# A change to a kernel

A Trainium2 kernel in Tile. Each change is traced through the code before it is run; then its result is given, and at the end why.

## The kernel

This version passes the check below.

~~~python
from contextlib import ExitStack
import concourse.bass as bass
import concourse.tile as tile
from concourse import mybir
from concourse._compat import with_exitstack
from concourse.masks import make_identity
F32 = mybir.dt.float32
F16 = mybir.dt.float16
I32 = mybir.dt.int32
U32 = mybir.dt.uint32
AF = mybir.ActivationFunctionType
ALU = mybir.AluOpType
AX = mybir.AxisListType
P = 128
S = 512
D = 128
NH = 8
C = 64
NC = S // C
NJ = S // P
NQ = S - (C - 1)
HID = 512
NE = 8
HG = 4
TCK = dict(schedule_with_timeline_sim=True)
PR = {}
from contextlib import nullcontext
BG = 0
BUFS = {
    "hf": 1, "v": 7, "vs": 1, "xg": 1, "b4": 1, "we": 2, "hh": 1, "hl": 1, "th0": 1, "th1": 1, "th2": 1, "ga": 1, "xn": 1, "xf": 1,
    "t": 3, "s": 4, "eT": 4, "dT": 3, "e": 2, "d": 2, "wf": 2, "w2": 3, "prod": 1, "gt": 1, "gx": 1, "lr": 1,
}
SAME = {
    "fs": "th0", "f1": "th1", "fy": "th2", "fx": "ga", "ehh": "xh", "ehl": "xl", "eb": "hf",
}
PSUM = {"a": 1, "e": 1, "c": 2, "q": 2, "y": 2}
TAGS = {}
OFF = {
    "p0": 0.0, "pq": 0.1, "a0": 0.3, "a1": 0.5, "a2": 0.6, "pe": 0.8, "pd": 1.5, "px": 2.3, "b0": 2.9, "b1": 3.1, "b2": 3.2, "pv": 3.9,
    "ss": 4.3, "comb": 4.8,
    "pre": -2.0, "l0": 0.4, "l0step": 2.6, "ew": 2.0, "ewstep": 2.0, "slots": 19.5, "scat": 20.0, "scatstep": 0.25,
    "tile": 31.0, "tilestep": 0.6, "fin": 54.0, "finstep": 1.0,
}
@with_exitstack
def kernel_body(ctx: ExitStack, tc: tile.TileContext, a: dict, out: bass.AP, taps=None, stages=3):
    nc = tc.nc
    x_d = a["x"]
    NB = x_d.shape[0]
    G = NB * NJ
    NT = G + NE
    const = ctx.enter_context(tc.tile_pool(name="const", bufs=1))
    dram = ctx.enter_context(tc.tile_pool(name="dram", bufs=1, space=bass.MemoryType.DRAM))
    sm = ctx.enter_context(tc.tile_pool(name="sm", bufs=2))
    wk = ctx.enter_context(tc.tile_pool(name="wk", bufs=2))
    psum = {}
    for tag, n in PSUM.items():
        psum[tag] = ctx.enter_context(tc.tile_pool(name="ps_" + tag, bufs=n, space=bass.MemoryType.PSUM))
    def ps(tag, name):
        tag = TAGS.get(tag, tag)
        return psum[tag].tile([P, 512], F32, tag=tag, name=name)
    def W(tag, shape, dt, name):
        t = SAME.get(tag, tag)
        return wk.tile(shape, dt, tag=t, name=name, bufs=BUFS.get(t, 2))
    def pr(k):
        return tc.high_priority(PR[k]) if k in PR else nullcontext()
    def tap(name, ap):
        if taps is not None:
            taps(nc, name, ap)
    def mm(o, l, r, start, stop):
        nc.tensor.matmul(o, lhsT=l, rhs=r, start=start, stop=stop)
    def mm3(o, wh, wl, rh, rl, start, stop):
        mm(o, wh, rl, start, False)
        mm(o, wh, rh, False, False)
        mm(o, wl, rh, False, stop)
    def load(name, shape, src, pool=const, eng=None):
        t = pool.tile(shape, F32, tag=name, name=name)
        (eng or nc.sync).dma_start(t[:], src)
        return t
    def split_to(hi, lo, src, scale=1.0, hi_on=None, lo_on=None):
        if hi_on in (None, nc.scalar):
            nc.scalar.activation(hi, src, AF.Copy, scale=scale)
        else:
            hi_on.tensor_scalar(hi, src, scale, None, ALU.mult)
        if lo_on is nc.gpsimd:
            nc.gpsimd.tensor_tensor(lo, src, hi, ALU.subtract)
        else:
            nc.vector.scalar_tensor_tensor(lo, src, scale, hi, ALU.mult, ALU.subtract)
    def split(src, shape, name, pool=const, scale=1.0):
        hi = pool.tile(shape, F16, tag=name + "h", name=name + "h")
        lo = pool.tile(shape, F16, tag=name + "l", name=name + "l")
        split_to(hi[:], lo[:], src, scale)
        return hi, lo
    def rsqrt(dst, src, shape, name):
        t = sm.tile(shape, F32, tag="rq", name=f"rq{name}")
        nc.vector.tensor_scalar(t[:].bitcast(I32), src.bitcast(I32), 1, None, ALU.logical_shift_right)
        nc.vector.tensor_scalar(dst.bitcast(I32), t[:].bitcast(I32), -1, 0x5F3759DF, ALU.mult, ALU.add)
        for _ in range(3):
            nc.vector.tensor_tensor(t[:], dst, dst, ALU.mult)
            nc.vector.scalar_tensor_tensor(t[:], t[:], -0.5, src, ALU.mult, ALU.mult)
            nc.vector.scalar_tensor_tensor(dst, t[:], 1.5, dst, ALU.add, ALU.mult)
    tok = lambda v: v.rearrange("(j p) d -> p j d", p=P)
    ident = const.tile([P, P], F32, tag="ident", name="ident")
    make_identity(nc, ident)
    mhalf = const.tile([P, NJ], F32, tag="mhalf", name="mhalf")
    nc.gpsimd.memset(mhalf[:], -0.5)
    ones = const.tile([P, 1], F32, tag="ones", name="ones")
    nc.gpsimd.memset(ones[:], 1.0)
    ones2 = const.tile([2, P], F16, tag="ones2", name="ones2")
    nc.gpsimd.memset(ones2[:], 1.0)
    onesq = const.tile([P, P], F32, tag="onesq", name="onesq")
    nc.gpsimd.memset(onesq[:], 1.0)
    delta = const.tile([P, NH, NJ, NC], F32, tag="delta", name="delta")
    nc.gpsimd.memset(delta[:], 0.0)
    for i in range(NC):
        nc.gpsimd.memset(delta[(i % 2) * C : (i % 2 + 1) * C, :, i // 2, i], 1.0)
    zrow = const.tile([C, D], F32, tag="zrow", name="zrow")
    nc.gpsimd.memset(zrow[:], 0.0)
    ln = const.tile([P, NB, NJ, 4], F32, tag="ln", name="ln")
    xrh = const.tile([P, NB, S], F16, tag="xrh", name="xrh")
    xrl = const.tile([P, NB, S], F16, tag="xrl", name="xrl")
    csum = const.tile([P, NB, NC], F32, tag="csum", name="csum")
    aff = const.tile([P, NE, G], F32, tag="aff", name="aff")
    posi = const.tile([P, G], I32, tag="posi", name="posi")
    alpha = const.tile([P, G], F32, tag="alpha", name="alpha")
    tei = const.tile([1, NT], I32, tag="tei", name="tei")
    wah = {k: const.tile([P, NH, D], F16, tag="h" + k, name="h" + k) for k in ("ka", "qa", "qb", "wv")}
    wal = {k: const.tile([P, NH, D], F16, tag="l" + k, name="l" + k) for k in ("ka", "qa", "qb", "wv")}
    x1_d = dram.tile([NB, S, D], F32, tag="x1_d", name="x1_d")
    x2_d = dram.tile([NB, S, 2 * D], F16, tag="x2_d", name="x2_d")
    s_d = dram.tile([NB, S, D], F32, tag="s_d", name="s_d")
    xslot = dram.tile([NT * P, 2 * D], F16, tag="xslot", name="xslot")
    yslot = dram.tile([NT * P, D], F32, tag="yslot", name="yslot")
    we_d = dram.tile([NE, P, 4 * HID], F16, tag="we_d", name="we_d")
    be_d = dram.tile([NE, 2, HID + D], F16, tag="be_d", name="be_d")
    act = nc.scalar
    xts = {}
    bg = nc.scalar if BG else nc.sync
    def load_x(b):
        xts[b] = W("xt", [P, NJ, D], F32, f"xt{b}")
        bg.dma_start(xts[b][:], tok(x_d[b]))
    load_x(0)
    wabc = W("t", [P, 3, D], F32, "wabc")
    act.dma_start(wabc[:], a["wabcT"].rearrange("k d e -> d k e"))
    babc = load("babc", [P, 3], a["babcT"], const, act)
    w1nn = W("wf", [P, 2, HID], F32, "w1nn")
    w2nn = W("w2", [P, 2, HID], F32, "w2nn")
    w1T, w1n, w2T, w2n = w1nn[:, 0], w1nn[:, 1], w2nn[:, 0], w2nn[:, 1]
    m4 = lambda v: v.rearrange("p (m d) -> p m d", m=4)
    act.dma_start(w1T, a["l0w1T"])
    act.dma_start(m4(w1n), a["l0w1"].rearrange("(m p) d -> p m d", p=P))
    b1 = load("b1", [P, 4], a["l0b1T"])
    nc.sync.dma_start(m4(w2T), a["l0w2T"].rearrange("(m p) d -> p m d", p=P))
    nc.sync.dma_start(w2n, a["l0w2"])
    b2 = load("b2", [P, 1], a["l0b2T"])
    cent = load("cent", [P, NE], a["centT"])
    wkT = W("wf", [P, NH, D], F32, "wkT")[:]
    wqT = W("w2", [P, NH, D], F32, "wqT")[:]
    few = W("xg", [P, 4, D], F32, "few")
    nc.sync.dma_start(wkT, a["wkT"])
    mw0 = few[:, 0]
    nc.sync.dma_start(mw0, a["mw0"])
    gsB = few[:, 2]
    nc.sync.dma_start(gsB, a["gs"].partition_broadcast(P).rearrange("p o d -> p (o d)"))
    gs = load("gs", [P, 1], a["gsT"])
    wv = W("b4", [P, NH, D], F32, "wv")
    nc.sync.dma_start(wv[:], a["wv"].rearrange("p (h d) -> p h d", h=NH))
    mw1 = load("mw1", [P, D], a["mw1"])
    mw1T = few[:, 1]
    nc.sync.dma_start(mw1T, a["mw1T"])
    gr = load("gr", [P, 1], a["grT"])
    grB = few[:, 3]
    nc.sync.dma_start(grB, a["gr"].partition_broadcast(P).rearrange("p o d -> p (o d)"))
    nc.sync.dma_start(wqT, a["wqT"])
    wst = load("wst", [P, NH], a["wstep"])
    wgt = load("wgt", [P, NH], a["wgate"])
    wmd = const.tile([P, 2, NH], F32, tag="wmd", name="wmd")
    nc.sync.dma_start(wmd[:, 0], a["wmom"])
    nc.sync.dma_start(wmd[:, 1], a["wdecay"])
    gam = load("gam", [P, NH], a["gammaT"])
    wc = W("w2", [P, NH, D], F32, "wc")
    nc.sync.dma_start(wc[:], a["wcomb"].rearrange("(h p) d -> p h d", p=P))
    lng = load("lng", [P, NE], a["lngT"])
    lnb = load("lnb", [P, NE], a["lnbT"])
    eb1 = W("eb", [NE, HID], F32, "eb1")
    nc.sync.dma_start(eb1[:], a["eb1"])
    eb2 = const.tile([NE, D], F32, tag="eb2", name="eb2")
    nc.sync.dma_start(eb2[:], a["eb2"])
    stile = load("stile", [1, NT, NE], a["stile"])
    wabh, wabl = split(wabc[:], [P, 3, D], "wabc")
    bhalf = const.tile([P, 3], F32, tag="bhalf", name="bhalf")
    nc.vector.tensor_scalar(bhalf[:], babc[:], 0.5, None, ALU.mult)
    s1 = const.tile([P, HID], F16, tag="s1", name="s1")
    nc.scalar.activation(s1[:], w1T, AF.Sign)
    s2 = const.tile([P, 4, D], F16, tag="s2", name="s2")
    nc.scalar.activation(s2[:], m4(w2T), AF.Sign)
    al1 = const.tile([P, 4], F32, tag="al1", name="al1")
    al2 = const.tile([P, 1], F32, tag="al2", name="al2")
    nc.scalar.activation(w1n, w1n, AF.Abs)
    nc.vector.tensor_reduce(al1[:], m4(w1n), AX.X, ALU.add)
    nc.vector.tensor_scalar(al1[:], al1[:], 1.0 / D, None, ALU.mult)
    nc.scalar.activation(w2n, w2n, AF.Abs)
    nc.vector.tensor_reduce(al2[:], w2n, AX.X, ALU.add)
    nc.vector.tensor_scalar(al2[:], al2[:], 1.0 / HID, None, ALU.mult)
    al2h = const.tile([P, 1], F32, tag="al2h", name="al2h")
    nc.vector.tensor_scalar(al2h[:], al2[:], 0.5, None, ALU.mult)
    b2h = const.tile([P, 1], F32, tag="b2h", name="b2h")
    nc.vector.tensor_scalar(b2h[:], b2[:], 0.5, None, ALU.mult)
    ceh, cel = split(cent[:], [P, NE], "cent", scale=16.0)
    def memory_weights_1():
        nc.gpsimd.tensor_tensor(wkT, wkT, gsB.unsqueeze(1).to_broadcast([P, NH, D]), ALU.mult)
        nc.vector.tensor_scalar(wst[:], wst[:], gs[:], None, ALU.mult)
        nc.vector.tensor_scalar(wgt[:], wgt[:], gr[:], None, ALU.mult)
        nc.vector.tensor_scalar(wmd[:, 0], wmd[:, 0], gs[:], None, ALU.mult)
        nc.vector.tensor_scalar(wmd[:, 1], wmd[:, 1], gs[:], -1.0, ALU.mult, ALU.mult)
        nc.vector.tensor_scalar(gs[:], gs[:], -16.0, None, ALU.mult)
        nc.vector.tensor_scalar(gam[:], gam[:], 1.0, None, ALU.add)
        split_to(wah["wv"][:], wal["wv"][:], wv[:], gs[:])
        nc.gpsimd.tensor_tensor(wqT, wqT, grB.unsqueeze(1).to_broadcast([P, NH, D]), ALU.mult)
        nc.gpsimd.tensor_tensor(wc[:], wc[:], gam[:].unsqueeze(2).to_broadcast([P, NH, D]), ALU.mult)
    def memory_weights_2(key):
        for g in range(2):
            pw = ps("q", f"pw{key}{g}")
            for h4 in range(4):
                h = g * 4 + h4
                l = wkT if key == "ka" else wqT
                r = wkT[:, h] if key == "qa" else mw0
                mm(pw[:, h4 * D : (h4 + 1) * D], l[:, h], r, True, True)
            hv = wah[key][:, g * 4 : g * 4 + 4].rearrange("p h d -> p (h d)")
            lv = wal[key][:, g * 4 : g * 4 + 4].rearrange("p h d -> p (h d)")
            split_to(hv, lv, pw[:], {"ka": 0.5, "qa": 1.0, "qb": 64.0}[key])
    memory_weights_1()
    wch, wcl = split(wc[:], [P, NH, D], "wc", scale=64.0)
    wsth, wstl = split(wst[:], [P, NH], "wst")
    wgth, wgtl = split(wgt[:], [P, NH], "wgt")
    w1eh, w1el = split(mw1[:], [P, D], "w1e", scale=16.0)
    w1dh, w1dl = split(mw1T, [P, D], "w1d", scale=8.0)
    nc.vector.tensor_scalar(mw1[:], mw1[:], 64.0, None, ALU.mult)
    w1vh, w1vl = split(mw1[:], [P, D], "w1v")
    lnm = const.tile([P, NE, NE], F32, tag="lnm", name="lnm")
    nc.gpsimd.memset(lnm[:], 0.0)
    for e in range(NE):
        nc.gpsimd.tensor_copy(lnm[:, e, e : e + 1], lnb[:, e : e + 1])
    nc.gpsimd.tensor_scalar(lng[:], lng[:], 8.0, None, ALU.mult)
    bacc_ = const.tile([NE, HID], F32, tag="bacc", name="bacc")
    nc.vector.tensor_copy(bacc_[:], eb1[:])
    def expert_weights(e):
        wf = W("b4", [P, 2, HID], F32, f"wf{e}")
        bg.dma_start(wf[:, 0], a["ew1"][e])
        bg.dma_start(wf[:, 1].rearrange("p (m d) -> p m d", m=4), a["ew2"][e].rearrange("(m p) d -> p m d", p=P))
        wo = W("we", [P, 4, HID], F16, f"wo{e}")
        split_to(wo[:, 0], wo[:, 1], wf[:, 0], lng[:, e : e + 1])
        split_to(wo[:, 2], wo[:, 3], wf[:, 1], 16.0, lo_on=None)
        bg.dma_start(we_d[e], wo[:].rearrange("p k f -> p (k f)"))
        pb = ps("y", f"pb{e}")
        mm(pb[:NE], lnm[:, e], wf[:, 0], True, True)
        nc.vector.tensor_tensor(bacc_[:], pb[:NE], bacc_[:], ALU.add)
        if e == NE - 1:
            for src, scale, r in ((bacc_, 8.0, slice(0, HID)), (eb2, 128.0, slice(HID, HID + D))):
                bf = W("hf", [NE, HID], F32, f"bf{r.start}")[:, : r.stop - r.start]
                nc.vector.tensor_scalar(bf, src[:], scale, None, ALU.mult)
                bo = W("th2", [NE, 2, HID], F16, f"bo{r.start}")[:, :, : r.stop - r.start]
                split_to(bo[:, 0], bo[:, 1], bf)
                bg.dma_start(be_d[:, :, r], bo)
    def clear_slots():
        zero = W("we", [P, 4, 2 * D], F16, "zero")
        nc.gpsimd.memset(zero[:], 0.0)
        for g in range(0, NT, 4):
            nc.sync.dma_start(xslot[g * P : (g + 4) * P, :].rearrange("(t p) d -> p t d", p=P), zero[:])
    def stats(xt, name):
        st = sm.tile([P, NJ, nc.vector.BN_STATS_DIM], F32, tag="bst", name=f"st{name}")
        mv = sm.tile([P, NJ, 2], F32, tag="bmv", name=f"mv{name}")
        for j in range(NJ):
            nc.vector.bn_stats(st[:, j], xt[:, j])
        for j in range(NJ):
            nc.vector.bn_aggr(mv[:, j], st[:, j])
        return mv
    def layer0(b):
        xt = xts[b]
        mv = stats(xt, f"a{b}")
        rs = sm.tile([P, 2, NJ], F32, tag="brs", name=f"rs{b}")
        nc.gpsimd.tensor_scalar(rs[:, 0], mv[:, :, 1], 1e-5, None, ALU.add)
        nc.gpsimd.tensor_tensor(rs[:, 0], rs[:, 0], mhalf[:], ALU.pow)
        nc.vector.scalar_tensor_tensor(rs[:, 1], mv[:, :, 0], -1.0, rs[:, 0], ALU.mult, ALU.mult)
        xn = W("xn", [P, NJ, D], F32, f"xn{b}")
        for j in range(NJ):
            nc.scalar.activation(xn[:, j], xt[:, j], AF.Identity, bias=rs[:, 1, j : j + 1], scale=rs[:, 0, j : j + 1])
        pt = ps("y", f"pt{b}")
        for j in range(NJ):
            nc.tensor.transpose(pt[:, j * P : (j + 1) * P], xn[:, j], ident[:])
        xh = W("xh", [P, S], F16, f"xh{b}")
        xl = W("xl", [P, S], F16, f"xl{b}")
        split_to(xh[:], xl[:], pt[:])
        yield
        hh = W("hh", [P, 4, S], F16, f"hh{b}")
        hl = W("hl", [P, 4, S], F16, f"hl{b}")
        for m in range(4):
            ph = ps("y", f"ph{b}_{m}")
            mm(ph[:], s1[:, m * P : (m + 1) * P], xh[:], True, False)
            mm(ph[:], s1[:, m * P : (m + 1) * P], xl[:], False, True)
            hf = W("hf", [P, S], F32, f"hf{b}_{m}")
            nc.scalar.activation(hf[:], ph[:], AF.Gelu, bias=b1[:, m : m + 1], scale=al1[:, m : m + 1])
            split_to(hh[:, m], hl[:, m], hf[:], hi_on=nc.vector, lo_on=nc.gpsimd)
            yield
        th = []
        for k in range(3):
            pp = ps("y", f"pp{b}_{k}")
            mm3(pp[:], wabh[:, k], wabl[:, k], xh[:], xl[:], True, True)
            t = W(f"th{k}", [P, S], F32, f"th{b}_{k}")
            if k == 1:
                nc.scalar.activation(t[:], pp[:], AF.Tanh, bias=babc[:, 1:2])
            else:
                nc.scalar.activation(t[:], pp[:], AF.Tanh, bias=bhalf[:, k : k + 1], scale=0.5)
            th.append(t)
            yield
        ga = W("ga", [P, S], F32, f"ga{b}")
        nc.gpsimd.tensor_scalar(ga[:], th[0][:], 0.5, 0.5, ALU.mult, ALU.add)
        nc.vector.scalar_tensor_tensor(th[1][:], th[0][:], 1.0, th[1][:], ALU.subtract, ALU.mult)
        nc.vector.tensor_tensor_scan(ga[:], ga[:], th[1][:], 0.0, ALU.mult, ALU.add)
        nc.vector.scalar_tensor_tensor(ga[:], th[2][:], 1.0, ga[:], ALU.add, ALU.mult)
        yield
        pz = ps("y", f"pz{b}")
        for m in range(4):
            mm(pz[:], s2[:, m], hh[:, m], m == 0, False)
            mm(pz[:], s2[:, m], hl[:, m], False, m == 3)
        z = W("th0", [P, S], F32, f"z{b}")
        nc.scalar.activation(z[:], pz[:], AF.Identity, bias=b2[:], scale=al2[:])
        tz = W("th1", [P, S], F32, f"tz{b}")
        nc.scalar.activation(tz[:], pz[:], AF.Tanh, bias=b2h[:], scale=al2h[:])
        nc.vector.scalar_tensor_tensor(z[:], tz[:], 1.0, z[:], ALU.add, ALU.mult)
        nc.gpsimd.tensor_tensor(z[:], z[:], ga[:], ALU.mult)
        yield
        po = ps("y", f"po{b}")
        for j in range(NJ):
            nc.tensor.transpose(po[:, j * P : (j + 1) * P], z[:, j * P : (j + 1) * P], ident[:])
        xb = xt[:].rearrange("p j d -> p (j d)")
        nc.vector.scalar_tensor_tensor(xb, po[:], -0.125, xb, ALU.mult, ALU.add)
        bg.dma_start(tok(x1_d[b]), xt[:])
        tap(f"x1_{b}", xt[:])
        yield
        mv = stats(xt, f"b{b}")
        va = sm.tile([P, 3, NJ], F32, tag="va", name=f"va{b}")
        rv = sm.tile([P, NJ], F32, tag="rv", name=f"rv{b}")
        rq = sm.tile([P, 3, NJ], F32, tag="rqo", name=f"rqo{b}")
        nc.vector.tensor_scalar(va[:, 0], mv[:, :, 1], 1e-5, None, ALU.add)
        nc.vector.reciprocal(rv[:], va[:, 0])
        nc.vector.tensor_tensor(rv[:], rv[:], mv[:, :, 1], ALU.mult)
        nc.vector.tensor_scalar(va[:, 1], rv[:], 1e-6, None, ALU.add)
        nc.vector.tensor_scalar(va[:, 2], rv[:], 1e-5, None, ALU.add)
        rsqrt(rq[:], va[:], [P, 3, NJ], f"p{b}")
        nc.vector.tensor_copy(ln[:, b, :, 1], rq[:, 0])
        nc.vector.scalar_tensor_tensor(ln[:, b, :, 0], mv[:, :, 0], -1.0, rq[:, 0], ALU.mult, ALU.mult)
        nc.vector.tensor_tensor(ln[:, b, :, 2], rq[:, 1], va[:, 1], ALU.mult)
        rr = sm.tile([P, NJ], F32, tag="rr", name=f"rr{b}")
        nc.vector.tensor_tensor(rr[:], rq[:, 0], rq[:, 1], ALU.mult)
        r3 = sm.tile([P, NJ, 2], F32, tag="r3", name=f"r3{b}")
        nc.vector.tensor_tensor(r3[:, :, 0], rq[:, 0], rq[:, 2], ALU.mult)
        nc.vector.tensor_tensor(r3[:, :, 1], ln[:, b, :, 0], rq[:, 2], ALU.mult)
        xr = W("xn", [P, NJ, D], F32, f"xr{b}")
        xf = W("xf", [P, NJ, D], F32, f"xf{b}")
        for j in range(NJ):
            nc.vector.tensor_scalar(
                xr[:, j], xt[:, j], mv[:, j, 0:1], rr[:, j : j + 1], ALU.subtract, ALU.mult
            )
            nc.scalar.activation(xf[:, j], xt[:, j], AF.Identity, bias=r3[:, j, 1:2], scale=r3[:, j, 0:1])
        xg = W("xg", [P, NJ, 2, D], F16, f"xg{b}")
        split_to(xg[:, :, 0], xg[:, :, 1], xf[:], lo_on=nc.gpsimd)
        bg.dma_start(tok(x2_d[b]), xg[:].rearrange("p j t d -> p j (t d)"))
        yield
        pt = ps("y", f"ptr{b}")
        for j in range(NJ):
            nc.tensor.transpose(pt[:, j * P : (j + 1) * P], xr[:, j], ident[:])
        split_to(xrh[:, b], xrl[:, b], pt[:])
        nc.vector.tensor_reduce(csum[:, b], pt[:].rearrange("p (c k) -> p c k", c=NC), AX.X, ALU.add)
        pa = ps("y", f"pa{b}")
        for j in range(NJ):
            r = slice(j * P, (j + 1) * P)
            mm3(pa[:, j * NE : (j + 1) * NE], xrh[:, b, r], xrl[:, b, r], ceh[:], cel[:], True, True)
        nc.vector.tensor_copy(
            aff[:, :, b * NJ : (b + 1) * NJ].rearrange("p e g -> p g e"),
            pa[:, : NJ * NE].rearrange("p (g e) -> p g e", g=NJ),
        )
    def slots():
        n = NE * G
        big = W("hh", [P, 4, n], F32, "slots0")
        gmask, incf, tot, rk = (big[:, k] for k in range(4))
        big = W("hl", [P, 3, NE, G], F32, "slots1")
        em8, oh, oh16 = (big[:, k] for k in range(3))
        oh16 = oh16.rearrange("p e g -> p (e g)").bitcast(F16)[:, :n]
        inc = incf.rearrange("p (e g) -> p e g", e=NE)
        sq2 = W("xf", [P, 4, P], F32, "slots2")
        upper = sq2[:, 0]
        up16, on16 = (sq2[:, k].bitcast(F16)[:, :P] for k in (1, 2))
        bg.dma_start(em8, a["em8"])
        bg.dma_start(upper, a["upper"])
        bg.dma_start(gmask, a["gmask"])
        nc.gpsimd.tensor_copy(up16, upper)
        nc.gpsimd.memset(on16, 1.0)
        B = lambda name, shape, dt=F32: const.tile(shape, dt, tag=name, name=name)
        amax = B("amax", [P, G])
        nc.vector.tensor_reduce(amax[:], aff[:].rearrange("p e g -> p g e"), AX.X, ALU.max)
        bc = lambda t: t[:].unsqueeze(1).to_broadcast([P, NE, G])
        nc.vector.tensor_tensor(oh, aff[:], bc(amax), ALU.is_equal)
        nc.vector.tensor_tensor(oh, oh, em8, ALU.mult)
        eid = B("eid", [P, G])
        nc.vector.tensor_reduce(eid[:], oh.rearrange("p e g -> p g e"), AX.X, ALU.min)
        nc.vector.tensor_tensor(oh, em8, bc(eid), ALU.is_equal)
        nc.vector.tensor_copy(oh16, oh.rearrange("p e g -> p (e g)"))
        prk = ps("y", "prk")
        mm(prk[:, :n], up16, oh16, True, True)
        nc.vector.tensor_copy(rk, prk[:, :n])
        ptot = ps("y", "ptot")
        mm(ptot[:, :n], on16, oh16, True, True)
        nc.vector.tensor_copy(tot, ptot[:, :n])
        nc.vector.tensor_tensor_scan(incf, gmask, tot, 0.0, ALU.mult, ALU.add)
        npd = B("npd", [P, NE], I32)
        nc.vector.tensor_scalar(npd[:], inc[:, :, G - 1], float(P - 1), None, ALU.add)
        nc.vector.tensor_scalar(npd[:], npd[:], 7, 7, ALU.logical_shift_right, ALU.logical_shift_left)
        npf = B("npf", [P, NE])
        nc.vector.tensor_copy(npf[:], npd[:])
        one8 = B("one8", [P, NE])
        nc.gpsimd.memset(one8[:], 1.0)
        ends = B("ends", [P, NE])
        nc.vector.tensor_tensor_scan(ends[:], one8[:], npf[:], 0.0, ALU.mult, ALU.add)
        nc.vector.tensor_tensor(npf[:], ends[:], npf[:], ALU.subtract)
        nc.vector.tensor_tensor(tot, incf, tot, ALU.subtract)
        nc.vector.tensor_tensor(tot, rk, tot, ALU.add)
        tv = tot.rearrange("p (e g) -> p e g", e=NE)
        nc.vector.tensor_tensor(tv, tv, npf[:].unsqueeze(2).to_broadcast([P, NE, G]), ALU.add)
        nc.vector.tensor_tensor(tv, tv, oh, ALU.mult)
        posf = B("posf", [P, G])
        nc.vector.tensor_reduce(posf[:], tv.rearrange("p e g -> p g e"), AX.X, ALU.add)
        nc.vector.tensor_copy(posi[:], posf[:])
        nc.vector.tensor_tensor(
            stile[:], stile[:], ends[0:1].unsqueeze(1).to_broadcast([1, NT, NE]), ALU.is_ge
        )
        tef = B("tef", [1, NT])
        nc.vector.tensor_reduce(tef[:], stile[:], AX.X, ALU.add)
        nc.vector.tensor_scalar(tei[:], tef[:], float(NE - 1), None, ALU.min)
        nc.vector.tensor_tensor(amax[:], amax[:], ln[:, :, :, 2].rearrange("p b j -> p (b j)"), ALU.mult)
        nc.scalar.activation(alpha[:], amax[:], AF.Tanh, scale=1.0 / 32)
        nc.vector.tensor_scalar(alpha[:], alpha[:], 0.5, 0.5, ALU.mult, ALU.add)
        tap("pos", posi[:])
        tap("tei", tei[:])
    def scatter(b):
        xg = W("xg", [P, NJ, 2 * D], F16, f"xs{b}")
        bg.dma_start(xg[:], tok(x2_d[b]))
        for j in range(NJ):
            g = b * NJ + j
            nc.gpsimd.indirect_dma_start(
                xslot[:, :],
                bass.IndirectOffsetOnAxis(ap=posi[:, g : g + 1].bitcast(U32), axis=0),
                xg[:, j],
                None,
            )
            yield
    def expert_tile(t):
        e = nc.sync.value_load(tei[0:1, t : t + 1], min_val=0, max_val=NE - 1)
        w = W("we", [P, 4, HID], F16, f"we{t}")
        nc.sync.dma_start(w[:].rearrange("p k f -> p (k f)"), we_d[bass.ds(e, 1)].rearrange("o p f -> (o p) f"))
        bb = W("be", [2, HID + D], F16, f"be{t}")
        nc.sync.dma_start(bb[:], be_d[bass.ds(e, 1)].rearrange("o k f -> (o k) f"))
        xs = W("xs", [P, 2, P], F16, f"xs{t}")
        nc.sync.dma_start_transpose(xs[:], xslot[t * P : (t + 1) * P, :])
        yield
        ph = ps("y", f"eh{t}")
        for m in range(4):
            r = slice(m * P, (m + 1) * P)
            mm3(ph[:, r], w[:, 0, r], w[:, 1, r], xs[:, 0], xs[:, 1], True, False)
            mm(ph[:, r], bb[:, r], ones2[:], False, True)
        hh = W("ehh", [P, HID], F16, f"ehh{t}")
        hl = W("ehl", [P, HID], F16, f"ehl{t}")
        nc.scalar.activation(hh[:], ph[:], AF.Relu)
        nc.vector.scalar_tensor_tensor(hl[:], ph[:], 0.0, hh[:], ALU.max, ALU.subtract)
        yield
        py = ps("y", f"ey{t}")[:, :D]
        for m in range(4):
            r = slice(m * P, (m + 1) * P)
            mm3(py, hh[:, r], hl[:, r], w[:, 2, r], w[:, 3, r], m == 0, False)
        mm(py, ones2[:], bb[:, HID:], False, True)
        ys = W("ys", [P, D], F32, f"ys{t}")
        nc.scalar.activation(ys[:], py, AF.Copy, scale=1.0 / 128)
        bg.dma_start(yslot[t * P : (t + 1) * P, :], ys[:])
    def finish(b):
        for i in range(0, NJ, 2):
            js = slice(i, i + 2)
            st = W("fs", [P, 2, D], F32, f"fs{b}_{i}")
            bg.dma_start(st[:], tok(s_d[b])[:, js])
            xo = W("f1", [P, 2, D], F32, f"f1{b}_{i}")
            bg.dma_start(xo[:], tok(x1_d[b])[:, js])
            yt = W("fy", [P, 2, D], F32, f"fy{b}_{i}")
            xn = W("fx", [P, 2, D], F32, f"fx{b}_{i}")
            for k in range(2):
                j = i + k
                g = b * NJ + j
                nc.gpsimd.indirect_dma_start(
                    yt[:, k], None, yslot[:, :], bass.IndirectOffsetOnAxis(ap=posi[:, g : g + 1].bitcast(U32), axis=0)
                )
                nc.scalar.activation(xn[:, k], xo[:, k], AF.Identity, bias=ln[:, b, j, 0:1], scale=ln[:, b, j, 1:2])
                nc.vector.scalar_tensor_tensor(yt[:, k], yt[:, k], alpha[:, g : g + 1], xn[:, k], ALU.mult, ALU.add)
            nc.scalar.activation(xn[:], yt[:], AF.Tanh, scale=0.5)
            nc.vector.scalar_tensor_tensor(yt[:], xn[:], 1.0, yt[:], ALU.add, ALU.mult)
            nc.gpsimd.tensor_tensor(yt[:], yt[:], st[:], ALU.mult)
            nc.gpsimd.tensor_tensor(yt[:], yt[:], xo[:], ALU.add)
            bg.dma_start(tok(out[b])[:, js], yt[:])
            yield
    pre = {}
    def prelude(b):
        xh, xl = xrh[:, b], xrl[:, b]
        prod = W("prod", [P, 2, NH, NC], F32, f"prod{b}")
        nc.vector.tensor_tensor(
            prod[:].rearrange("p k h c -> p (k h) c"),
            wmd[:].rearrange("p k h -> p (k h)").unsqueeze(2).to_broadcast([P, 2 * NH, NC]),
            csum[:, b].unsqueeze(1).to_broadcast([P, 2 * NH, NC]),
            ALU.mult,
        )
        pgt = ps("y", f"pgate{b}")[:, : 2 * NH * NC]
        mm(pgt, onesq[:], prod[:].rearrange("p k h c -> p (k h c)"), True, True)
        gt = W("gt", [P, 2, NH, NC], F32, f"gt{b}")
        nc.scalar.activation(gt[:].rearrange("p k h c -> p (k h c)"), pgt, AF.Tanh, scale=0.5 / C)
        nc.gpsimd.tensor_scalar(gt[:], gt[:], 0.5, 0.5, ALU.mult, ALU.add)
        nc.gpsimd.memset(gt[:, :, :, 0], 0.0)
        yield
        pl = ps("y", f"pl{b}")
        og = W("og", [P, NJ, NH], F32, f"og{b}")
        lr = W("lr", [P, NJ, NH], F32, f"lr{b}")
        nc.gpsimd.memset(og[:], 0.0)
        for k in range(NJ):
            r = slice(k * P, (k + 1) * P)
            mm3(pl[:, k * NH : (k + 1) * NH], xh[:, r], xl[:, r], wsth[:], wstl[:], True, True)
        pgo = pl[:, NJ * NH : 2 * NJ * NH]
        for k in range(NJ):
            n = min(P, NQ - k * P)
            q0 = C - 1 + k * P
            mm3(pgo[:n, k * NH : (k + 1) * NH], xh[:, q0 : q0 + n], xl[:, q0 : q0 + n], wgth[:], wgtl[:], True, True)
        nc.scalar.activation(lr[:].rearrange("p k h -> p (k h)"), pl[:, : NJ * NH], AF.Tanh, scale=0.5)
        nc.vector.tensor_scalar(lr[:], lr[:], 1.0, -0.005, ALU.add, ALU.mult)
        nc.scalar.activation(og[:, :3].rearrange("p k h -> p (k h)"), pgo[:, : 3 * NH], AF.Tanh, scale=0.5)
        nc.scalar.activation(og[: NQ - 3 * P, 3], pgo[: NQ - 3 * P, 3 * NH : 4 * NH], AF.Tanh, scale=0.5)
        nc.vector.tensor_scalar(og[:], og[:], 1.0, 0.25 / 64, ALU.add, ALU.mult)
        yield
        sh = [P, NH, NJ, NC]
        f2 = lambda t: t.rearrange("p h i c -> p (h i c)")
        gx = W("gx", [P, 2, NH * NJ * NC], F32, f"gx{b}")
        g4 = gx[:].rearrange("p k (h i c) -> p k h i c", h=NH, i=NJ)
        for k in range(2):
            nc.gpsimd.tensor_copy(g4[:, k], gt[:, k].unsqueeze(2).to_broadcast(sh))
        wt = W("wt", sh, F32, f"wt{b}")
        nc.vector.tensor_tensor_scan(gx[:, 0], gx[:, 0], delta[:].rearrange("p h i c -> p (h i c)"), 0.0, ALU.mult, ALU.add)
        nc.vector.tensor_tensor_scan(f2(wt[:]), gx[:, 1], gx[:, 0], 0.0, ALU.mult, ALU.add)
        for k in range(NJ):
            nc.gpsimd.tensor_tensor(wt[:, :, k], wt[:, :, k], lr[:, k].unsqueeze(2).to_broadcast([P, NH, NC]), ALU.mult)
        tap(f"wt{b}", wt[:])
        pre[b] = (xh, xl, wt, og)
    groups = {}
    accs = {}
    def group(b, g):
        if (b, g) not in groups:
            if g == 0:
                accs[b] = W("acc", [P, NJ, D], F32, f"acc{b}")
            v = []
            ss = sm.tile([P, NJ, HG], F32, tag="ss", name=f"ss{b}_{g}", bufs=2)
            groups[b, g] = (v, ss)
        return groups[b, g]
    KW = [NQ - P * i for i in range(NJ)]
    KO = [sum(KW[:i]) for i in range(NJ + 1)]
    def weigh(n, w, lh, ll, qh, ql):
        wf = W("wf", [P, KO[NJ]], F32, f"wf{n}")
        w2 = W("w2", [P, 2, KO[NJ]], F16, f"w2{n}")
        for k, bl in enumerate(((0,), (1,), (2, 3))):
            pc = ps("c", f"pc{n}{k}")
            for i in bl:
                o = KO[i] - KO[bl[0]]
                r = slice(i * P, (i + 1) * P)
                mm3(pc[:, o : o + KW[i]], lh[:, r], ll[:, r], qh[:, i * P :], ql[:, i * P :], True, True)
            for i in bl:
                o = KO[i] - KO[bl[0]]
                m = KW[i] - 1
                nc.vector.tensor_tensor(
                    wf[:, KO[i] : KO[i] + m].rearrange("p (c k) -> p c k", k=C),
                    pc[:, o : o + m].rearrange("p (c k) -> p c k", k=C),
                    w[:, i, 2 * i : NC - 1].unsqueeze(2).to_broadcast([P, m // C, C]),
                    ALU.mult,
                )
                nc.vector.tensor_scalar(
                    wf[:, KO[i] + m : KO[i + 1]], pc[:, o + m : o + m + 1], w[:, i, NC - 1 : NC], None, ALU.mult
                )
            r = slice(KO[bl[0]], KO[bl[-1] + 1])
            split_to(w2[:, 0, r], w2[:, 1, r], wf[:, r], lo_on=SC_LO[k])
            yield
        wts[n] = w2
    wts = {}
    SC_LO = [nc.gpsimd, nc.vector, nc.gpsimd]
    def weighted(o, t, w2):
        for i in range(NJ):
            r = slice(KO[i], KO[i + 1])
            mm3(o[:, i * P :], t[:, i], t[:, NJ + i], w2[:, 0, r], w2[:, 1, r], False, i == NJ - 1)
    def attend(b, h):
        xh, xl, wt, og = pre[b]
        n = f"{b}_{h}"
        p0 = ps("a", f"p0_{n}")
        mm3(p0[:], wah["ka"][:, h], wal["ka"][:, h], xh, xl, True, True)
        t = W("t", [P, S], F32, f"t{n}")
        nc.scalar.activation(t[:], p0[:], AF.Tanh)
        sf = W("sf", [P, S], F32, f"sf{n}")
        nc.vector.scalar_tensor_tensor(sf[:], t[:], 1.0, p0[:], ALU.add, ALU.mult)
        s = W("s", [P, 2, S], F16, f"s{n}")
        split_to(s[:, 0], s[:, 1], sf[:], lo_on=nc.gpsimd)
        nc.vector.scalar_tensor_tensor(sf[:], t[:], 1.0, sf[:], ALU.subtract, ALU.mult)
        nc.gpsimd.tensor_tensor(t[:], t[:], sf[:], ALU.subtract)
        yield
        xqh, xql = xh[:, C - 1 :], xl[:, C - 1 :]
        pq = ps("q", f"pq{n}")[:, :NQ]
        mm3(pq, wah["qa"][:, h], wal["qa"][:, h], xqh, xql, True, True)
        q2 = W("qf", [P, 2, NQ], F16, f"qf{n}")
        split_to(q2[:, 0], q2[:, 1], pq, 1.0 / 16)
        yield
        yield from weigh(f"a{n}", wt[:, h], xh, xl, q2[:, 0], q2[:, 1])
        pe = ps("e", f"pe{n}")
        mm3(pe[:], wah["wv"][:, h], wal["wv"][:, h], xh, xl, True, False)
        mm3(pe[:], w1eh[:], w1el[:], s[:, 0], s[:, 1], False, True)
        e = W("e", [P, 2, S], F16, f"e{n}")
        split_to(e[:, 0], e[:, 1], pe[:], 1.0 / 16)
        eT = W("eT", [P, 2 * NJ, D], F16, f"eT{n}")
        nc.sync.dma_start_transpose(eT[:], e[:].rearrange("p t s -> p (t s)"))
        yield
        pd = ps("a", f"pd{n}")
        mm3(pd[:], w1dh[:], w1dl[:], e[:, 0], e[:, 1], True, True)
        nc.vector.scalar_tensor_tensor(t[:], t[:], 1.0, pd[:], ALU.add, ALU.mult)
        d = W("d", [P, 2, S], F16, f"d{n}")
        split_to(d[:, 0], d[:, 1], t[:], lo_on=nc.gpsimd)
        dT = W("dT", [P, 2 * NJ, D], F16, f"dT{n}")
        nc.sync.dma_start_transpose(dT[:], d[:].rearrange("p t s -> p (t s)"))
        yield
        px = ps("q", f"px{n}")[:, :NQ]
        mm3(px, wah["qb"][:, h], wal["qb"][:, h], xqh, xql, True, False)
        weighted(px, dT, wts.pop(f"a{n}"))
        sq = W("sq", [P, NQ], F32, f"sq{n}")
        nc.scalar.activation(sq[:], px, AF.Tanh, scale=1.0 / 128)
        nc.vector.scalar_tensor_tensor(sq[:], sq[:], 1.0, px, ALU.add, ALU.mult)
        s2_ = W("s2", [P, 2, NQ], F16, f"sx{n}")
        split_to(s2_[:, 0], s2_[:, 1], sq[:], lo_on=nc.gpsimd)
        yield
        yield from weigh(f"b{n}", wt[:, h], s[:, 0], s[:, 1], s2_[:, 0], s2_[:, 1])
        v, ss = group(b, h // HG)
        hg = h % HG
        pv = ps("q", f"pv{n}")[:, :NQ]
        mm3(pv, w1vh[:], w1vl[:], s2_[:, 0], s2_[:, 1], True, False)
        weighted(pv, eT, wts.pop(f"b{n}"))
        v2 = W("v", [P, 2, S], F16, f"v{n}")
        nc.gpsimd.memset(v2[:, :, NQ:], 0.0)
        split_to(v2[:, 0, :NQ], v2[:, 1, :NQ], pv, 2.0**-13)
        v.append(v2)
        vT = W("vT", [P, 2, NJ, D], F16, f"vT{n}")
        nc.sync.dma_start_transpose(vT[:].rearrange("p t j d -> p (t j) d"), v2[:].rearrange("p t s -> p (t s)"))
        yield
        vs = W("vs", [P, NJ, D], F32, f"vs{n}")
        nc.gpsimd.tensor_tensor(vs[:], vT[:, 0], vT[:, 1], ALU.add)
        for k in range(NJ):
            nc.scalar.activation(vs[:, k], vs[:, k], AF.Square, accum_out=ss[:, k, hg : hg + 1])
    def combine(b, g):
        og = pre[b][3]
        v, ss = groups[b, g]
        acc = accs[b]
        hs = slice(g * HG, (g + 1) * HG)
        sc = sm.tile([P, NJ, HG], F32, tag="sc", name=f"sc{b}_{g}", bufs=2)
        rq = sm.tile([P, NJ, HG], F32, tag="scq", name=f"scq{b}_{g}", bufs=2)
        nc.vector.tensor_scalar(ss[:], ss[:], 1.0 / D, 1e-6, ALU.mult, ALU.add)
        rsqrt(rq[:], ss[:], [P, NJ, HG], f"c{b}_{g}")
        nc.vector.tensor_tensor(sc[:], og[:, :, hs], rq[:], ALU.mult)
        yield
        for hg in range(HG):
            h = g * HG + hg
            py = ps("y", f"py{b}_{h}").rearrange("p (k d) -> p k d", k=NJ)
            for k in range(NJ):
                m = min(P, NQ - k * P)
                r = slice(k * P, k * P + m)
                mm3(py[:m, k], v[hg][:, 0, r], v[hg][:, 1, r], wch[:, h], wcl[:, h], True, True)
                if h == 0:
                    nc.vector.tensor_scalar(acc[:m, k], py[:m, k], sc[:m, k, hg : hg + 1], None, ALU.mult)
                else:
                    nc.vector.scalar_tensor_tensor(
                        acc[:m, k], py[:m, k], sc[:m, k, hg : hg + 1], acc[:m, k], ALU.mult, ALU.add
                    )
            yield
        if g == NH // HG - 1:
            sv = s_d[b]
            nc.sync.dma_start(sv[: C - 1, :], zrow[: C - 1, :])
            nc.sync.dma_start(sv[C - 1 : C - 1 + 3 * P, :].rearrange("(k p) d -> p k d", p=P), acc[:, :3])
            nc.sync.dma_start(sv[C - 1 + 3 * P :, :], acc[: NQ - 3 * P, 3])
            tap(f"s_{b}", acc[:, :3])
            tap(f"s3_{b}", acc[:65, 3])
    work = []
    def add(t0, dt, f, *args):
        work.append((t0, len(work), dt, f, args))
    def run():
        import heapq
        heapq.heapify(work)
        n = len(work)
        live = {}
        while work:
            t, k, dt, f, args = heapq.heappop(work)
            if f is not None:
                i = 0
                gen = f(*args)
                if gen is None:
                    continue
                t0 = t
            else:
                gen, t0, i = args
            try:
                next(gen)
            except StopIteration:
                continue
            i += 1
            nt = t0 + (dt[i] if isinstance(dt, (list, tuple)) else i * dt)
            heapq.heappush(work, (nt, k, dt, None, (gen, t0, i)))
    o = OFF
    add(-3.0, 0.01, layer0, 0)
    for i, key in enumerate(("ka", "qa", "qb")):
        add(-2.9 + 0.05 * i, 0, memory_weights_2, key)
    stg = [o[k] for k in ("p0", "pq", "a0", "a1", "a2", "pe", "pd", "px", "b0", "b1", "b2", "pv", "ss")]
    for b in range(NB):
        add(NH * b + o["pre"], 0.05, prelude, b)
        for h in range(NH):
            add(NH * b + h, stg, attend, b, h)
        for g in range(NH // HG):
            add(NH * b + g * HG + HG - 1 + o["comb"], [0, 0.2, 0.4, 0.6, 0.8, 1.0], combine, b, g)
        if b:
            add(min(o["l0"] + o["l0step"] * (b - 1), NH * b - 4), o["l0step"] / 13, layer0, b)
            add(min(o["l0"] + o["l0step"] * (b - 1), NH * b - 4) - 1.5, 0, load_x, b)
    last = min(o["slots"], NH * NB)
    shift = last - o["slots"]
    add(-0.5, 0, clear_slots)
    for e in range(NE):
        add(o["ew"] + o["ewstep"] * min(e, (last - o["ew"]) / o["ewstep"] * e / NE), 0, expert_weights, e)
    add(last, 0, slots)
    for b in range(NB):
        add(o["scat"] + shift + NJ * b * o["scatstep"], o["scatstep"], scatter, b)
    for t in range(NT):
        add(o["tile"] + shift + t * o["tilestep"], [0, 0.8, 1.1], expert_tile, t)
    for b in range(NB):
        add(max(o["fin"] + shift + b * o["finstep"], o["tile"] + shift + NT * o["tilestep"] + 1.2, NH * (b + 1) + 5.6), o["finstep"] / 2, finish, b)
    run()
def constants(nb):
    import numpy as np
    f = np.float32
    G = nb * NJ
    em8 = np.broadcast_to((np.arange(NE, dtype=f) - NE)[None, :, None], (P, NE, G))
    upper = np.triu(np.ones((P, P), f), 1)
    gmask = np.ones((P, NE, G), f)
    gmask[:, :, 0] = 0
    stile = np.broadcast_to((np.arange(G + NE, dtype=f) * P)[None, :, None], (1, G + NE, NE))
    return {
        "em8": np.ascontiguousarray(em8),
        "upper": upper,
        "gmask": gmask.reshape(P, NE * G),
        "stile": np.ascontiguousarray(stile),
    }
def host_arrays(i):
    import numpy as np
    f = lambda v: np.ascontiguousarray(v)
    g = {k: np.asarray(v) for k, v in i.items()}
    wkv = g["L1_attn_w_kv"]
    wk, wv = wkv[:, : NH * D], wkv[:, NH * D :]
    per_head_T = lambda w: f(w.reshape(D, NH, D).transpose(2, 1, 0))
    return {
        "x": f(g["L0_attn_inputs"]),
        "wabcT": f(np.stack([g["L0_attn_Wa"].T, g["L0_attn_Wb"].T, g["L0_attn_Wc"].T])),
        "babcT": f(np.stack([g["L0_attn_ba"], g["L0_attn_bb"], g["L0_attn_bc"]], 1)),
        "l0w1": f(g["L0_ffn_w1"]),
        "l0w1T": f(g["L0_ffn_w1"].T),
        "l0b1T": f(g["L0_ffn_b1"].reshape(4, P).T),
        "l0w2": f(g["L0_ffn_w2"]),
        "l0w2T": f(g["L0_ffn_w2"].T),
        "l0b2T": f(g["L0_ffn_b2"].reshape(D, 1)),
        "gs": f(g["L1_attn_store_norm_g"].reshape(1, D)),
        "gr": f(g["L1_attn_retrieve_norm_g"].reshape(1, D)),
        "gsT": f(g["L1_attn_store_norm_g"].reshape(D, 1)),
        "grT": f(g["L1_attn_retrieve_norm_g"].reshape(D, 1)),
        "wkT": per_head_T(wk),
        "wqT": per_head_T(g["L1_attn_w_q"]),
        "wv": f(wv),
        "wstep": f(g["L1_attn_w_step"]),
        "wmom": f(g["L1_attn_w_mom"]),
        "wdecay": f(g["L1_attn_w_decay"]),
        "wgate": f(g["L1_attn_w_gate"]),
        "wcomb": f(g["L1_attn_w_combine"]),
        "gammaT": f(g["L1_attn_mh_gamma"].reshape(NH, D).T),
        "mw0": f(g["L1_attn_mem_w0"]),
        "mw1": f(g["L1_attn_mem_w1"]),
        "mw1T": f(g["L1_attn_mem_w1"].T),
        "centT": f(g["L1_ffn_centroids"].T),
        "lngT": f(g["L1_ffn_ln_g"].T),
        "lnbT": f(g["L1_ffn_ln_b"].T),
        "ew1": f(g["L1_ffn_w1"]),
        "eb1": f(g["L1_ffn_b1"]),
        "ew2": f(g["L1_ffn_w2"]),
        "eb2": f(g["L1_ffn_b2"]),
        **constants(g["L0_attn_inputs"].shape[0]),
    }
def kernel(**inputs):
    import concourse.bacc as bacc
    from concourse.bass_utils import run_bass_kernel_spmd
    arrays = host_arrays(inputs)
    nc = bacc.Bacc("TRN2", target_bir_lowering=False, num_devices=1)
    a = {
        k: nc.dram_tensor(f"in_{k}_dram", v.shape, mybir.dt.from_np(v.dtype), kind="ExternalInput").ap()
        for k, v in arrays.items()
    }
    out = nc.dram_tensor("out_0_dram", arrays["x"].shape, F32, kind="ExternalOutput").ap()
    with tile.TileContext(nc, **TCK) as tc:
        kernel_body(tc, a, out)
    r = run_bass_kernel_spmd(nc, [{f"in_{k}_dram": v for k, v in arrays.items()}], core_ids=[0])
    return r.results[0]["out_0_dram"]
~~~

## The check

Each version is built for the chip and then run in the instruction-level simulator with its race detector on. The run must end, and the outputs must be finite and agree with the reference within bounds. A version can fail by a data race, a semaphore race, a deadlock, NaN or inf, wrong values, a read of memory that it has not written, or a refusal by the build. The simulator fills memory that was never written with NaN and refuses most reads of bytes that still belong to an earlier tile. Tile gives a tile its slot at its first write; tiles of one tag take their slots in the order in which the code first writes them, while other ready work may be reordered; a deadlock over slots is found when the kernel is built.

## Change 1, to the kernel above

~~~diff
--- before.py
+++ after.py
@@ -35,11 +35,12 @@
 }
 PSUM = {"a": 1, "e": 1, "c": 2, "q": 2, "y": 2}
 TAGS = {}
+L0D = [0, 0.4, 0.6, 0.8, 1.0, 1.2, 1.4, 1.6, 1.8, 2.0, 2.5, 2.9, 3.9]
 OFF = {
     "p0": 0.0, "pq": 0.1, "a0": 0.3, "a1": 0.5, "a2": 0.6, "pe": 0.8, "pd": 1.5, "px": 2.3, "b0": 2.9, "b1": 3.1, "b2": 3.2, "pv": 3.9,
     "ss": 4.3, "comb": 4.8,
-    "pre": -2.0, "l0": 0.4, "l0step": 2.6, "ew": 2.0, "ewstep": 2.0, "slots": 19.5, "scat": 20.0, "scatstep": 0.25,
-    "tile": 31.0, "tilestep": 0.6, "fin": 54.0, "finstep": 1.0,
+    "pre": -2.0, "l0": 0.4, "l0step": 2.6, "ew": 2.0, "ewstep": 2.0, "slots": 21.0, "scat": 21.5, "scatstep": 0.25,
+    "tile": 34.0, "tilestep": 0.6, "fin": 54.0, "finstep": 1.0,
 }
 @with_exitstack
 def kernel_body(ctx: ExitStack, tc: tile.TileContext, a: dict, out: bass.AP, taps=None, stages=3):
@@ -379,22 +380,23 @@
             aff[:, :, b * NJ : (b + 1) * NJ].rearrange("p e g -> p g e"),
             pa[:, : NJ * NE].rearrange("p (g e) -> p g e", g=NJ),
         )
+    kept = {}
+    def slot_constants():
+        for k, shape in (("em8", [P, NE, G]), ("upper", [P, P]), ("gmask", [P, NE * G])):
+            kept[k] = load(k, shape, a[k])[:]
+        for k in ("up16", "on16"):
+            kept[k] = const.tile([P, P], F16, tag=k, name=k)[:]
+        nc.gpsimd.tensor_copy(kept["up16"], kept["upper"])
+        nc.gpsimd.memset(kept["on16"], 1.0)
     def slots():
         n = NE * G
-        big = W("hh", [P, 4, n], F32, "slots0")
-        gmask, incf, tot, rk = (big[:, k] for k in range(4))
-        big = W("hl", [P, 3, NE, G], F32, "slots1")
-        em8, oh, oh16 = (big[:, k] for k in range(3))
-        oh16 = oh16.rearrange("p e g -> p (e g)").bitcast(F16)[:, :n]
+        big = W("hh", [P, 2, n], F32, "slots0")
+        incf, tot = (big[:, k] for k in range(2))
+        big = W("hl", [P, 2, n], F32, "slots1")
+        rk, oh = big[:, 0], big[:, 1].rearrange("p (e g) -> p e g", e=NE)
+        oh16 = W("s2", [P, n], F16, "slots2")[:]
         inc = incf.rearrange("p (e g) -> p e g", e=NE)
-        sq2 = W("xf", [P, 4, P], F32, "slots2")
-        upper = sq2[:, 0]
-        up16, on16 = (sq2[:, k].bitcast(F16)[:, :P] for k in (1, 2))
-        bg.dma_start(em8, a["em8"])
-        bg.dma_start(upper, a["upper"])
-        bg.dma_start(gmask, a["gmask"])
-        nc.gpsimd.tensor_copy(up16, upper)
-        nc.gpsimd.memset(on16, 1.0)
+        em8, gmask, up16, on16 = (kept[k] for k in ("em8", "gmask", "up16", "on16"))
         B = lambda name, shape, dt=F32: const.tile(shape, dt, tag=name, name=name)
         amax = B("amax", [P, G])
         nc.vector.tensor_reduce(amax[:], aff[:].rearrange("p e g -> p g e"), AX.X, ALU.max)
@@ -716,6 +718,7 @@
             heapq.heappush(work, (nt, k, dt, None, (gen, t0, i)))
     o = OFF
     add(-3.0, 0.01, layer0, 0)
+    add(-0.4, 0, slot_constants)
     for i, key in enumerate(("ka", "qa", "qb")):
         add(-2.9 + 0.05 * i, 0, memory_weights_2, key)
     stg = [o[k] for k in ("p0", "pq", "a0", "a1", "a2", "pe", "pd", "px", "b0", "b1", "b2", "pv", "ss")]
@@ -726,8 +729,9 @@
         for g in range(NH // HG):
             add(NH * b + g * HG + HG - 1 + o["comb"], [0, 0.2, 0.4, 0.6, 0.8, 1.0], combine, b, g)
         if b:
-            add(min(o["l0"] + o["l0step"] * (b - 1), NH * b - 4), o["l0step"] / 13, layer0, b)
-            add(min(o["l0"] + o["l0step"] * (b - 1), NH * b - 4) - 1.5, 0, load_x, b)
+            t0 = o["l0"] + o["l0step"] * (b - 1)
+            add(t0, L0D, layer0, b)
+            add(t0 - 1.5, 0, load_x, b)
     last = min(o["slots"], NH * NB)
     shift = last - o["slots"]
     add(-0.5, 0, clear_slots)
~~~

### Trace

1. The diff, hunk by hunk.
   - `L0D` is new, with 13 offsets for `layer0`. In `OFF`, `slots` goes 19.5→21.0, `scat` 20.0→21.5, `tile` 31.0→34.0.
   - `slot_constants` is new: const tiles `em8`, `upper`, `gmask` (sync DMA), and `up16`, `on16` (GpSimd writes).
   - `slots` now takes `hh` as [P,2,n] F32, `hl` as [P,2,n] F32 and `s2` as [P,n] F16. It drops `xf` and its three DMAs, copy and memset.
   - The work list adds `slot_constants` at -0.4. `layer0(b)` takes `L0D`, and the `min(..., NH * b - 4)` goes.

2. Is `L0D` long enough? `layer0` yields once after the first split, four times over m, three over k, then after `ga`, after `z`, after `x1_d` and after `x2_d`: 12 yields. `run()` reads `dt[i]` for i=1..12, and 13 entries give indices 0..12. For b=1 the old minimum was min(0.4, 4)=0.4; for b=2, min(3.0, 12)=3.0. The start times do not move.

3. A body now spans 3.9 while the next starts 2.6 later, so neighbouring bodies interleave. Does a one-slot tag have its second tile written before the first one's last reader in code order?
   - `xn`: `xn1` at 0.4, used up in that step. `xn2` at 3.0, used up there. `xr1` at 0.4+2.9=3.3, read by the transposes at 4.3. `xn3` at 5.6, `xr2` at 5.9, read at 6.9. `xn4` at 8.2. The lifetimes are disjoint.
   - `hh`, `hl`: from t0+0.4 to t0+2.0; the next pair starts at t0+3.0.
   - `th0`, `th1`, `th2`, `ga`: t0+1.2 to t0+2.5 (`z` takes `th0` at 2.0, is read by `po` at 2.5); the next begins at t0+3.8.
   - `xf`, `xg`: born and consumed in the 2.9 step.
   - `xt`, two slots: `load_x(b+2)` comes at t0+5.2-1.5=t0+3.7, after the last read of `xt(b)` at t0+2.9.
   - PSUM `y`, two banks: each of `pt`, `ph`, `pp`, `pz`, `po`, `ptr`, `pa` is written and evacuated in one step, so the interleaving leaves no bank held over a yield.
   No slot cycle is introduced.

4. Do consumers still follow `layer0` in code order? `prelude(1)` at 6.0 needs `xrh[:,1]`, written at 4.3; `prelude(2)` at 14 needs 6.9. The batch count is not printed. For eight batches, b=7 starts at 16.0 and writes `aff` at 19.9, before `slots` at 21.0; fewer batches end earlier, and for two batches `last`=16 against 4.3. `ln` and `x2_d` come at t0+2.9, again before `slots` and `scatter`. The order holds.

5. `scatter(b)` starts at 21.5+b with four steps of 0.25; its last DMA is at +0.75 and `xs{b+1}` is allocated at +1.0, so the single `xg` slot passes on cleanly. Tiles start at 34.0; with NT=40 the last ends at 34+23.4+1.1=58.5, and `finish` starts no earlier than 34+24+1.2=59.2. `yslot` is written before it is gathered. `xslot` rows are scattered by 29.25, before the first transposing load at 34.0.

6. `expert_weights(7)` writes `bf` in `hf` and `bo` in `th2`. With `last`=21, (19/2)·7/8=8.31, so min gives 7 and time 16.0, unchanged. `layer0(6)` begins at 13.4 and last uses `th2` at 15.2 and `hf` at 14.4; `layer0(7)` takes `hf` at 16.4 and `th2` at 17.6. Both tags are free between.

7. Does everything in `slots` have a writer first? `kept` is filled at -0.4: `em8` [P,NE,G], `upper` [P,P], `gmask` [P,NE*G] match the host shapes in `constants`. `up16` comes from `upper` by GpSimd copy, SBUF to SBUF; `on16` from memset. `oh` is written by `is_equal` before its multiply; `oh16` by `tensor_copy` before both matmuls; `rk` from `prk`, `tot` from `ptot`, `incf` by the scan. `oh` is a [P,NE,G] view of `big[:, 1]`, flattened again for the copy. The matmul operands are both F16, and the output n is at most 256 columns for eight batches, inside one bank. No stale read appears.

8. The removed `xf` tile took its DMA and cast waits with it; the const tiles have one writer and later readers, which Tile orders by access. They never share a slot, so no reuse hazard remains there.

9. Tag `s2` has two slots and is also held by attention. Could `slots2` block it? With attention index k, `sx` is born at k+2.3 and last read at k+3.9. At 21.0, k=18 (20.3 to 21.9) is live and k=17 ended at 20.9. `slots2` takes the free slot and is finished within `slots`; `sx19` follows at 21.3. Even if `sx19` waited for `sx18`, does `pv18` at 21.9 depend on `sx19`? It needs its own weights (20.9 to 21.2) and a `q` bank. `px19` takes a `q` bank at 21.3, but it is read only by the Tanh and by the `sq` update, which do not need `sx19`. That bank frees, so `pv18` can run. No cycle closes.

10. Does the added const space fit? For eight batches: const before about 52740 B, including `xrh`+`xrl` 16384, `wah`+`wal` 16384, `wch`+`wcl` 4096. `sm` 576·2=1152. `wk` tags sum to 152040 (largest: `v` 14336, `w2` 12336, `wf` 8224, `s`, `eT`, `we` 8192 each). New: 1024+512+1024+256+256=3072. Total 209004; rounding each tile up to 32 B adds about 756, giving 209760. The Trainium skill's SBUF page gives 224 KiB active less 16 KiB of descriptor scratch, 208 KiB = 212992. About 3.2 KiB remains. The `s2`, `hh` and `hl` maxima do not grow (512 against 1796, 2048 against 4096).

11. Weighing. No fault was found. The tightest points are the SBUF total and the shared `s2` slot; the riskiest new access is the write of `oh16`, closed by `pv17` at 20.9 releasing a slot and by the matmuls inside `slots` releasing it again. The version is expected to pass.

Verdict before the run: it passes the check (chance of passing: 86 in 100).

### Result

The version passed the check.

## Why change 1 passed

A near version read memory that it had not written, or went out of bounds:

~~~text
RuntimeError: Attempt to read data for sbuf tensor aff_110 (id: 17) accessed memory that's partially uninitialized
~~~

From that version to this one:

~~~diff
--- before.py
+++ after.py
@@ -40,6 +40,6 @@
     "p0": 0.0, "pq": 0.1, "a0": 0.3, "a1": 0.5, "a2": 0.6, "pe": 0.8, "pd": 1.5, "px": 2.3, "b0": 2.9, "b1": 3.1, "b2": 3.2, "pv": 3.9,
     "ss": 4.3, "comb": 4.8,
-    "pre": -2.0, "l0": 0.4, "l0step": 2.6, "ew": 2.0, "ewstep": 2.0, "slots": 19.5, "scat": 20.0, "scatstep": 0.25,
-    "tile": 31.0, "tilestep": 0.6, "fin": 54.0, "finstep": 1.0,
+    "pre": -2.0, "l0": 0.4, "l0step": 2.6, "ew": 2.0, "ewstep": 2.0, "slots": 21.0, "scat": 21.5, "scatstep": 0.25,
+    "tile": 34.0, "tilestep": 0.6, "fin": 54.0, "finstep": 1.0,
 }
 @with_exitstack
~~~

Code order decides. `run()` emits the pieces by their times, and a read emitted before its writer reads bytes that nothing has written; that part comes from the code, and the message shows the result. With `L0D` the last piece of `layer0(b)`, which copies `pa` into `aff`, comes at t0 + 3.9. For b = 7, t0 = 0.4 + 2.6·6 = 16.0, so that copy stands at 19.9. `slots` reads all of `aff` in the `tensor_reduce` that fills `amax`.

The near version kept `"slots": 19.5`, 0.4 ahead of the copy. The last batch's columns were therefore unwritten, hence "sbuf tensor aff_110" and "partially uninitialized". This version's `"slots": 21.0` puts the read 1.1 behind the copy. In the earlier passing kernel the pieces were 2.6/13 = 0.2 apart, the copy fell at 16.0 + 2.4 = 18.4, and 19.5 was late enough.

The two results also fix the batch count. The copy is at 2.6·NB − 0.9, above 19.5 and below 21.0 only for NB = 8. `scat` and `tile` moved later by 1.5 and 3.0; no run shows whether the old values would have failed beside the new `slots`.

On a chip. No chip run of this version is shown, and a pass in the simulator leaves that open.

The trace in hindsight. Step 4 decided it: "writes `aff` at 19.9, before `slots` at 21.0" is exactly the order that the near version broke. The SBUF sum in step 10 recounts to 209004 B, or 209760 B with 32 B rounding, against about 208 KiB. Step 4's "The batch count is not printed" was true, and the trace took eight as a case; the two results confirm eight. The build settles the space doubt of step 10, and the slot doubts of steps 3 and 9 ended without a deadlock.

To carry over. When a change stretches a producer's steps in a timed work list, recompute the last producer's final time and compare it with every fixed start time of a consumer that reads the whole buffer.
